# A change to a kernel

A Trainium2 kernel in raw Bass. Each change is traced through the code before it is run; then its result is given, and at the end why.

## The inputs

From the reference program:

~~~python
kernel_name = 'mk_perceiver_d2_seqx_r4_950e23'
~~~

The reference program's inputs, by name, type and shape:

~~~text
x: float32 [8, 64, 512]
ctx_512: float32 [8, 1601, 128]
L0_xattn_Wq: float32 [512, 512]
L0_xattn_Wkv_expand: float32 [1024, 128]
L0_xattn_Wout: float32 [512, 512]
L0_attn_w_qkv: float32 [512, 1536]
L0_attn_w_proj: float32 [512, 512]
L0_ffn_Wg: float32 [2, 512, 8]
L0_ffn_bg: float32 [2, 8]
L0_ffn_Wup: float32 [6, 512, 256]
L0_ffn_bup: float32 [6, 256]
L0_ffn_Wsw: float32 [6, 256, 256]
L0_ffn_bsw: float32 [6, 256]
L0_ffn_Wdn: float32 [6, 256, 512]
L0_ffn_bdn: float32 [6, 512]
L0_ffn_Wsu: float32 [512, 512]
L0_ffn_bsu: float32 [512]
L0_ffn_Wsa: float32 [256, 256]
L0_ffn_bsa: float32 [256]
L0_ffn_Wsd: float32 [512, 512]
L0_ffn_bsd: float32 [512]
L1_xattn_Wq: float32 [2048, 512]
L1_xattn_w_kc_q: float32 [16, 128, 384]
L1_xattn_w_kc_kv: float32 [16, 128, 128]
L1_xattn_W_qr: float32 [16, 384, 64]
L1_xattn_W_kr: float32 [16, 128, 64]
L1_xattn_Wo: float32 [512, 2048]
L1_attn_W_in: float32 [4384, 512]
L1_attn_conv_w: float32 [2304, 4]
L1_attn_conv_b: float32 [2304]
L1_attn_dt_bias: float32 [32]
L1_attn_A_log: float32 [32]
L1_attn_D_param: float32 [32]
L1_attn_norm_w: float32 [2048]
L1_attn_W_out: float32 [512, 2048]
L1_ffn_gate_w: float32 [512, 8]
L1_ffn_Wg: float32 [8, 512, 256]
L1_ffn_Wu: float32 [8, 512, 256]
L1_ffn_Wd: float32 [8, 256, 512]
L1_ffn_A: float32 [8, 512, 16]
L1_ffn_B: float32 [8, 16, 512]
~~~

## The kernel

This version passes the check below. Parts that the changes do not touch are left out, as marked.

~~~python
from contextlib import ExitStack
import numpy as np
import concourse.bass as bass
from concourse import mybir
F32 = mybir.dt.float32
F32R = mybir.dt.float32r
BF16 = mybir.dt.bfloat16
ALU = mybir.AluOpType
ACT = mybir.ActivationFunctionType
AX_X = mybir.AxisListType.X
P = 128
B, S, H = 8, 64, 512
T = B * S
# ... lines 14 to 22 left out
XH, XQ, XR = 16, 384, 64
QT = XQ // P
# ... lines 25 to 58 left out
CONSTANTS, CONSTANT_COLS = offsets([
    ("ident", P), ("mean", P), ("rope", P), ("causal", S), ("upto", S), ("after", P),
    ("cos_b", S), ("sin_b", S), ("cos_q", QT * S), ("sin_q", QT * S),
# ... lines 62 to 70 left out
def shape_constants():
# ... lines 72 to 96 left out
    tiles = lambda a: a.reshape(QT, P, S).transpose(1, 0, 2)
    own = query_order()
    by_source = np.concatenate([own[P:2 * P], own[:P], own[2 * P:]])
    put("cos_q", tiles(np.cos(fq)[own]))
# ... lines 101 to 113 left out
def lay_out(i):
# ... lines 115 to 167 left out
    to_rotary = i["L1_xattn_W_qr"][:, own, :].reshape(XH, QT, P, XR).transpose(0, 2, 1, 3).reshape(XH, P, QT * XR)
# ... lines 169 to 238 left out
def perceiver_stack(nc, x_in, ctx_first, ctx_in, weights, small_in, constants_in, rope_k_in, rotary_in_dram, x_out):
    starts = plan_starts()
    last_stage = LAST_STAGE
    with ExitStack() as held:
        def sb(name, shape, dt=F32, scope=None):
            return (scope or held).enter_context(nc.sbuf_tensor(name, shape, dt))
        def sem(name):
            return held.enter_context(nc.semaphore(name))
# ... lines 247 to 256 left out
        psum = held.enter_context(nc.psum_tensor("psum", [P, 8, 512], F32))
        def bank(k):
            return psum[:, k, :]
        def by_batch(ap):
            return ap.rearrange("p (b s) -> p b s", s=S)
# ... lines 262 to 293 left out
        with ExitStack() as scope:
# ... lines 295 to 297 left out
            logit_p = psum[:, 4, 0:32].rearrange("p (g e) -> p g e", g=G)
            gate_p = psum[:, 4, 32:288].rearrange("p (a g e) -> p a g e", a=8, g=G)
            sum_p = psum[:, 4, 288:292].rearrange("p (g o) -> p g o", g=G)
            pairs_p = psum[:, 5, :].rearrange("p (a g e j) -> p a g e j", a=2, g=G, e=NE)
# ... lines 302 to 317 left out
        with ExitStack() as scope:
            hk_pair = sb("hk_pair", [P, 2, 2, T], F32R, scope)
            by_sin, shift, rotary_q = xc, xc[:, QT, :], rstd
            turned = sb("turned", [P, 2, QT, T], F32, scope)
            rotary_w = sb("rotary_w", [P, ROTARY_HEADS, QT * XR + P], F32, scope)
# ... lines 323 to 398 left out
        q_halves_moved, q_rotary, q_rotary_in = sem("q_halves_moved"), sem("q_rotary"), sem("q_rotary_in")
# ... lines 400 to 402 left out
        q_by_cos, q_by_sin, q_rotated = sem("q_by_cos"), sem("q_by_sin"), sem("q_rotated")
# ... lines 404 to 537 left out
        def _(pool):
# ... lines 539 to 549 left out
            def context_steps(b, buffer, reused):
# ... lines 551 to 562 left out
                pool.tensor_tensor(kv[:, early, :], kv[:, early, :], kv_turn[:, early, :], ALU.add).then_inc(kv_half, 1)
                if reused:
                    pool.wait_ge(qu_low, 4 * b - 2)
                pool.tensor_tensor(kv[:, late, :], kv[:, late, :], kv_turn[:, late, :], ALU.add).then_inc(kv_step, 1)
# ... lines 567 to 589 left out
            def first_context_steps():
                half = CD // 2
                pool.wait_ge(ctx_loaded, 16)
                for a, tiles in enumerate((slice(0, 7), slice(7, KT))):
# ... lines 594 to 602 left out
                    pool.tensor_tensor(kv[:, tiles, :], kv[:, tiles, :], kv_turn[:, tiles, :], ALU.add
# ... lines 604 to 726 left out
        def pair_bank(h):
            return 1 if h % 2 == 0 else 5
# ... lines 729 to 746 left out
        def _(pe):
# ... lines 748 to 986 left out
            def two_tiles(n, slot, act, first_bank, signal, kts=FT):
                chunk_ready(n)
                wide(slot, 0, act, bank(first_bank), kts).then_inc(signal, 1)
                wide(slot, kts, act, bank(first_bank + 1), kts).then_inc(chunk_used, 1)
# ... lines 991 to 1051 left out
                    if norm is not None and m == FT - 1:
                        means(norm, (0, 1))
                    for k in range(2):
                        mm = product(bank(4 + m), quarter_tile(n + m // 2, 2 * (m % 2) + k),
                                     lambda part, k=k: mid_pairs[:, e % 2, part, k, :],
                                     stop=e == NE - 1 and k == 1)
                    if m % 2:
                        mm.then_inc(chunk_used, 1)
                    elif e == NE - 1:
                        mm.then_inc(mixed_out, 1)
            if runs("C"):
                layer_norm(2, 2)
            for p in range(2 if runs("C") else 0):
                if p:
                    second_opening()
                else:
                    n = up_chunk(0, 0, 0)
                    pe.wait_ge(setup, 10)
                    chunk_ready(n)
                    chunk_ready(n + 1)
                    normal_tiles(2, [(bank(0), lambda f: quarter_tile(n, f), chunk_used),
                                     (bank(1), lambda f: quarter_tile(n + 1, f), chunk_used),
                                     (bank(4)[0:NE, :], gate_tile(0), logits)])
                up_tile(p, 1, 0)
                turn_logits(p)
                if p:
                    up_tile(p, 1, 1)
                    second_products(p, 0)
                    up_tile(p, 2, 0)
                    turn_rows(p)
                    up_tile(p, 2, 1)
                    pe.wait_ge(hid_high, 2 * (NE + 1) + 2)
                else:
                    second_products(p, 0)
                    up_tile(p, 1, 1)
                    turn_rows(p)
                    pe.wait_ge(hid_high, 2 + 1)
                    up_tile(p, 2, 0)
                pe.wait_ge(rows_in, p + 1)
                for e in range(4):
                    spread_row(e, C_SPREAD_BANKS[e])
                second_products(p, 1)
                if p == 0:
                    up_tile(p, 2, 1)
                for m in (0, 3, 1, 2):
                    pe.wait_ge(spread_in, SPREAD_0[p] + (3, 5, 6, 4)[m])
                    pe.matmul(bank(4 + m), bias_r[:, m * P:(m + 1) * P], w_rows[:, :], start=True, stop=False)
                down_products(p, 0)
                for e in range(2, NE):
                    second_products(p, e)
                    if e < NE - 1:
                        up_tiles(p, e + 1)
                    down_products(p, e - 1)
                down_products(p, NE - 1, 3 if p else None)
            if runs("D"):
                layer_norm(3, 2)
                def head_states(h):
                    n = DB + 2 * h - 1
                    chunk_ready(n)
                    pe.wait_ge(hk_low, h)
                    wide(n % 2, 0, xn, bank(0)).then_inc(chunk_used, 1)
                def turn_keys(b, part, k_bank):
                    if isinstance(b, int) and b == 0:
                        pe.wait_ge(kv_step, 3)
                    elif part == 0:
                        pe.wait_ge(kv_half, b)
                    elif part == 2:
                        pe.wait_ge(kv_step, 3 * b + 3)
                    for k in range(*KEY_TILES[part]):
                        rows = P if k < KT - 1 else LASTK
                        at = (k - KEY_TILES[part][0]) * P
                        mm = pe.transpose(bank(k_bank)[:, at:at + rows], kv[0:rows, k, :],
                                          constant("ident", rows)[:, 0:rows])
                    mm.then_inc(keys_t, 1)
                def first_keys(part):
                    pe.wait_ge(keys_high, part) if part else pe.wait_ge(hk_low, XH)
                    turn_keys(0, part, KEYS_BANK)
                def head_queries(h):
                    n = query_chunk(h)
                    chunk_ready(n)
# ... lines 1132 to 1140 stand in the diff
                            first_keys(1)
                        if k == 1:
                            mm.then_inc(q_big, 1)
                            if h == XH - 1:
                                first_keys(2)
                    mm.then_inc(chunk_used, 1)
                def rotary_queries(h, k_bank=4):
                    slot = h % ROTARY_HEADS
                    if h in (0, 2, ROTARY_HEADS):
                        pe.wait_ge(rotary_loaded[(0, 2, ROTARY_HEADS).index(h)], 16)
                    if h:
                        pe.wait_ge(q_rotary_in, h)
                    pe.wait_ge(q_rotated, QT * h + QT)
                    for side in range(2):
                        pe.matmul(bank(k_bank)[side * XR:(side + 1) * XR, :], rotary_w[:, slot, side * XR:(side + 1) * XR],
                                  turned[:, h % 2, side, :], start=True, stop=False)
                    for side in range(2):
                        mm = pe.matmul(bank(k_bank)[side * XR:(side + 1) * XR, HALVES[side]],
                                       rotary_w[:, slot, 2 * XR:3 * XR], turned[:, h % 2, 2, HALVES[side]],
                                       start=False, stop=True)
                    mm.then_inc(q_rotary, 1)
                def latent_queries(h, k_bank=7):
                    pe.wait_ge(q_rotary_in, h + 1)
                    if h:
                        pe.wait_ge(q_lat_in, h + 1)
                    pe.matmul(bank(k_bank), rotary_w[:, h % ROTARY_HEADS, QT * XR:QT * XR + P], rotary_q[:, :],
                              start=True, stop=True).then_inc(q_lat, 1)
                for n in (DB, DB + 1):
                    chunk_ready(n)
                normal_tiles(3, [(bank(0), slot_tile(DB % 2, 0), chunk_used)],
                             [(bank(6), slot_tile((DB + 1) % 2, 0), chunk_used)])
                for h in range(XH):
                    head_queries(h)
                    if h == XH - 2:
                        first_keys(0)
                    if h == XH - 1:
                        first_keys(3)
                    if h:
                        rotary_queries(h - 1)
                    if h < XH - 2:
                        head_states(h + 2)
                    if h:
                        latent_queries(h - 1)
                def score_row(i, k, r, chunks=range(4)):
                    unit, buffer, keys = 8 * i + k, k % 2, (k // 4) % 2
                    if r == 0:
                        pe.wait_ge(qu_low, unit + 1)
                        if k % 4 == 0:
                            pe.wait_ge(keys_low, 4 * (2 * i + k // 4) + 4)
                    banks = row_banks(unit, r)
                    for c in chunks:
                        if isinstance(unit, int) and (unit, r) == (1, 0):
                            pe.wait_ge(exp_done, 6 if c < 3 else 9)
                        elif banks == (0, 1, 2, 3):
                            pe.wait_ge(exp_done, 6 * unit + 3 * r + (1, 1, 2, 3)[c])
                        elif r == 0 and c == 3:
                            pe.wait_ge(q_rotary_in, XH - 1)
                        elif r == 1 and c == 2:
                            pe.wait_ge(q_rotary_in, XH)
                        elif r == 1 and c == 3:
                            pe.wait_ge(q_lat_in, XH + 1)
                        product(bank(banks[c])[:, 0:402],
                                lambda part: q_pair[:, buffer, part, r * P:(r + 1) * P],
                                lambda part, c=c: kv_t[:, keys, part, 400 * c:400 * c + 402],
                                start=True, stop=True).then_inc(scored, 1)
                def turn_exp(i, k, q, k_bank):
                    if q == 0:
                        pe.wait_ge(exp_done, 6 * (8 * i + k) + 9)
                    for t in range(2 * q, min(2 * q + 2, KT)):
                        rows = P if t < KT - 1 else LASTK
                        for r in range(2):
                            at = (t % 2) * 256 + r * P
                            mm = pe.transpose(bank(k_bank)[0:rows, at:at + P],
                                              expo[:, k % 2, r, t * P:t * P + rows], constant("ident"))
                    mm.then_inc(exp_t, 1)
                def add_values(i, k, q):
                    unit, buffer = 8 * i + k, (k // 4) % 2
                    if q == 0:
                        if k % 4 == 0:
                            pe.wait_ge(values_split, 2 * i + k // 4 + 1)
                        pe.wait_ge(inverted, unit + 1)
                        pe.wait_ge(context_done, unit + 1)
                        for r in range(2):
                            pe.transpose(bank(6)[:, 256 + P * r:256 + P * r + P],
                                         sums[:, 1, r:r + 1].broadcast_to([P, P]), constant("ident"))
                    pe.wait_ge(exp_t_low, 7 * unit + q + 1)
                    for t in range(2 * q, min(2 * q + 2, KT)):
                        rows = P if t < KT - 1 else LASTK
                        cols = slice((t % 2) * 256, (t % 2) * 256 + 256)
                        mm = product(bank(6)[:, 0:256],
                                     lambda part, t=t, rows=rows: kv_pair[0:rows, buffer, part, t, :],
                                     lambda part, rows=rows, cols=cols: expo_t[0:rows, q % 4, part, cols],
                                     start=t == 0, stop=t == KT - 1)
                    if q == 6:
                        mm.then_inc(context_sum, 1)
                def value_latents(h, slot, buffer):
                    chunk_ready(D3B + h)
                    pe.wait_ge(ctx_low, h + 1)
                    return product(bank(buffer), tile_of(slot, 0), lambda part: ctx_pair[:, buffer, part, :],
                                   start=True, stop=True)
                def units(i, last):
                    for k in range(8):
                        unit, batch = 8 * i + k, turned_batch(i, k, last)
                        groups = context_groups(k, last)
                        per_values = {4: (1, 1, 1, 1), 5: (1, 2, 1, 1) if k % 4 == 0 else (2, 1, 1, 1), 6: (2, 2, 1, 1)
                                      }[len(groups)]
                        groups = iter(groups)
                        def turn(count):
                            for _ in range(count):
                                kind, q, k_bank, (before, n) = next(groups)
                                if before == "keys":
                                    pe.wait_ge(keys_low, 4 * batch + n + 1)
                                else:
                                    pe.wait_ge(exp_t_low, 7 * unit + n + 1)
                                if kind == "keys":
                                    turn_keys(batch, q, k_bank)
                                else:
                                    turn_exp(i, k, q, k_bank)
                        def turn_ahead(q):
                            if q == 0:
                                pe.wait_ge(exp_t_low, 7 * unit + 7)
                            if k < 7:
                                turn_exp(i, k + 1, q, TURN_BANKS[q])
                            elif not last:
                                turn_exp(i + 1, 0, q, TURN_BANKS[q])
                        if k < 7:
                            score_row(i, k + 1, 1)
                        elif not last:
                            score_row(i + 1, 0, 1)
                        if last and k == 7:
                            value_latents(0, D3B % 2, 0).then_inc(chunk_used, 1)
                        for q in range(4):
                            add_values(i, k, q)
                            turn(per_values[q])
                            if last and k == 7 and q == 0:
                                value_latents(1, (D3B + 1) % 2, 1).then_inc(lat_done, 1)
                        if k < 6:
                            score_row(i, k + 2, 0)
                        elif not last:
                            score_row(i + 1, k - 6, 0)
                        for q in range(3):
# ... lines 1282 to 1288 stand in the diff
                latent_queries(XH - 1, 3)
                score_row(0, 0, 1, range(2, 4))
                score_row(0, 1, 0)
                for q in range(3):
                    turn_exp(0, 0, q, TURN_BANKS[q])
                for i in range(B // 2 - 1):
                    units(i, False)
                units(B // 2 - 1, True)
                def latent_outputs(h, n, slot, first_tile, buffer, last=False):
                    chunk_ready(n)
                    pe.wait_ge(lat_low, h + 1)
                    for m in range(FT):
                        if isinstance(h, int) and h == 0 and m == 2:
                            pe.wait_ge(context_done, 4 * B + 1)
                            open_sums((2,))
                        if last and m == FT - 1:
                            means(4, (0,))
                        mm = product(bank(4 + m), tile_of(slot, first_tile + m),
                                     lambda part: lat_pair[:, buffer, part, :], stop=last)
                        if last and m < FT - 1:
                            mm.then_inc(d_out, 1)
                    mm.then_inc(chunk_used, 1)
                open_sums((0, 1, 3))
                latent_outputs(0, D3B + 1, (D3B + 1) % 2, 1, 0)
                def latent_head(h, j):
                    slot = (D3B + j) % 2
                    value_latents(h, slot, j % 2).then_inc(lat_done, 1)
                    latent_outputs(h - 1, D3B + h, slot, 1, 1 - j % 2)
                latent_head(2, 2)
                with pe.Fori(1, 7) as i:
                    for j in (1, 2):
                        latent_head(2 * i + j, j)
                latent_head(XH - 1, XH - 1)
                latent_outputs(XH - 1, D3B + XH, (D3B + XH) % 2, 0, (XH - 1) % 2, True)
            if runs("E"):
                layer_norm(4, 1)
                chunk_ready(EB)
                normal_tiles(4, [(bank(conv_bank(0, 0)), slot_tile(EB % 2, 0), bc_done),
                                 (bank(conv_bank(0, 1)), slot_tile(EB % 2, FT), chunk_used)])
                dt_w = small_at("dt_w").rearrange("p (k h) -> p k h", h=MH)
                for g in range(G):
                    for k in range(FT):
                        mm = pe.matmul(bank(2)[:, g * MH:(g + 1) * MH], xc[:, k, g * P:(g + 1) * P], dt_w[:, k, :],
                                       start=k == 0, stop=k == FT - 1)
                mm.then_inc(dt_done, 1)
                def state_scores():
                    pe.wait_ge(conv_silu, 2)
                    for g in range(G):
                        for half in range(2):
                            cols = slice((2 * g + half) * S, (2 * g + half + 1) * S)
                            mm = pe.matmul(bank(7)[half * S:(half + 1) * S, g * S:(g + 1) * S], bc_t[:, 0, cols],
                                           bc_t[:, 1, cols], start=True, stop=True)
                    mm.then_inc(g_done, 1)
                def inner_tiles(i):
                    chunk_ready(EB + 1 + 2 * i)
                    for m in range(2):
                        if i:
                            pe.wait_ge(conv_step, 6 * i + 3 * m + 3)
                        wide((EB + 1) % 2, FT * m, xn, bank(conv_bank(i + 1, m))).then_inc(chunk_used if m else xs_done, 1)
                def gate_tiles(i):
                    if i:
                        pe.wait_ge(gate_silu, 2 * i)
                    else:
                        pe.wait_ge(dt_step, 1)
                    two_tiles(EB + 2 + 2 * i, EB % 2, xn, 2, gate_done)
                def decay_sums(i):
                    if i:
                        pe.wait_ge(mixed, 2 * i)
                    else:
                        pe.wait_ge(g_masked, 1)
                    for half in range(2):
                        pe.wait_ge(decay_ready, 2 * i + half + 1)
                        pe.wait_ge(decay_low, 2 * i + half + 1)
                        for part in range(2):
                            mm = pe.matmul(bank(6 + half), after_r[:, :],
                                           decay_in[:, i % 2, part, 2 * half:2 * half + 2, :, :]
                                           .rearrange("p g h t -> p (g h t)"), start=part == 0, stop=part == 1)
                        mm.then_inc(decay_sum, 1)
                def turn_inner(i):
                    pe.wait_ge(conv_silu, 2 * i + 4)
# ... lines 1369 to 1426 left out
            if runs("F"):
# ... lines 1428 to 1466 left out
                def expert_f(e, n, slot):
                    pe.wait_ge(silu_done, 2 * (2 * NE + e))
                    two_tiles(n, slot, xn, 0, first)
                    pe.wait_ge(mid_low, 2 * (2 * NE + e))
                    two_tiles(n + 1, 1 - slot, xn, 2, second)
# ... lines 1472 to 1476 left out
        def _(act):
# ... lines 1478 to 1522 left out
            def attention_inverse(u):
# ... lines 1524 to 1527 left out
                act.activation(inv[:, :, :], psum[:, first:first + 2, 0:2 * P], ACT.Ln).then_inc(inv_log, 1)
# ... lines 1529 to 1618 left out
            if runs("D"):
                layer_norm(3)
                def latent_queries_in(h):
                    act.wait_ge(q_lat, h + 1)
                    act.copy(big[:, :].rearrange("p (b c) -> p b c", b=B)[:, :, h * S:(h + 1) * S],
                             by_batch(bank(7 if h < XH - 1 else 3))).then_inc(q_lat_in, 1)
# ... lines 1625 to 1627 left out
                def moved_halves(h):
# ... lines 1629 to 1631 left out
                    for to in range(2):
                        act.copy(shift[to * XR:(to + 1) * XR, :], bank(3)[(1 - to) * XR:(2 - to) * XR, :]
                                 ).then_inc(q_halves_moved, 1)
                def rotary_queries_in(h):
                    act.wait_ge(q_rotary, h + 1)
# ... lines 1637 to 1676 left out
                def exps(i, k, r, step):
                    buffer = k % 2
                    banks = row_banks(8 * i + k, r)
                    if step == 0:
                        act.wait_ge(max_done, 2 * (8 * i + k) + r + 1)
                        act.activation(expo[:, buffer, r, 0:800].rearrange("p (c n) -> p c n", c=2),
                                       psum[:, banks[0]:banks[0] + 2, 0:400], ACT.Exp, bias=neg_m[:, r:r + 1],
# ... lines 1684 to 1694 left out
                def head_context(h, buffer):
                    act.copy(by_batch(ctx_pair[:, buffer, 0, :]),
# ... lines 1697 to 1883 left out
        def _(dve):
# ... lines 1885 to 1923 left out
            def add_tile(m, k):
                dve.tensor_tensor(x[:, m, :], x[:, m, :], bank(k), ALU.add).then_inc(x_ready, 1)
# ... lines 1926 to 1950 left out
            def rope_parts(f):
                for side, (out, raw) in enumerate(((q_t[:, :], q_raw), (k_t[:, 0, :], k_raw))):
# ... lines 1953 to 1955 left out
                    for to, table in ((out, "cos_b"), (raw[:, :], "sin_b")):
                        dve.tensor_tensor(by_batch(to), by_batch(bank(side)), over_batches(constant(table)),
                                          ALU.mult).then_inc(rope_steps, 1)
            def rope_sums(f):
                for side, out in enumerate((q_t[:, :], k_t[:, 0, :])):
                    dve.wait_ge(qk_turned, 2 * f + side + 1)
                    dve.tensor_tensor(out, out, bank(side), ALU.add).then_inc(rope_steps, 1)
            def attention_shifts(u):
                dve.wait_ge(scores, u + 1)
                score_blocks = [psum[:, 3 + 2 * pair:5 + 2 * pair, 0:4 * S].rearrange("p h (c k) -> p h c k", k=S)
# ... lines 1966 to 1969 left out
                for pair in range(2):
                    heads = slice(2 * pair, 2 * pair + 2)
                    dve.wait_ge(maxed, 2 * u + pair + 1)
                    dve.tensor_tensor(prob[:, u % 2, heads, :, :], score_blocks[pair],
                                      neg_max[:, heads, :].unsqueeze(3).broadcast_to([P, 2, 4, S]), ALU.add
# ... lines 1975 to 2023 left out
            def take_top(value, count, weights_in):
# ... lines 2025 to 2031 left out
                step(dve.tensor_tensor(pairs_p[:, 0, :, :, :], pairs_p[:, 0, :, :, :], ties_s[:, :, :, :], ALU.add))
                step(dve.tensor_reduce(gate_p[:, 3, :, :], pairs_p[:, 0, :, :, :], AX_X, ALU.add))
# ... lines 2034 to 2043 left out
            def gate_c(p):
# ... lines 2045 to 2049 left out
                step(dve.tensor_tensor(gate_p[:, 0, :, :], logit_p, over_tokens, ALU.add))
                step(dve.tensor_reduce(gate_col[:, 0, :, :], gate_p[:, 0, :, :], AX_X, ALU.max))
                step(dve.tensor_tensor(gate_s[:, 0, :, :], logit_p, over_tokens, ALU.add))
# ... lines 2053 to 2055 left out
                step(dve.tensor_reduce(gate_col[:, 1, :, :], gate_p[:, 4, :, :], AX_X, ALU.add))
# ... lines 2057 to 2060 left out
            def gate_f():
# ... lines 2062 to 2065 left out
                step(dve.tensor_reduce(gate_col[:, 1, :, :], gate_p[:, 2, :, :], AX_X, ALU.add))
# ... lines 2067 to 2071 left out
                step(dve.tensor_reduce(sum_p, gate_p[:, 4, :, :], AX_X, ALU.add))
# ... lines 2073 to 2113 left out
                for m in range(2):
                    dve.wait_ge(mid_step, 4 * expert + m + 1)
                    dve.tensor_tensor(mid[:, m, :], mid[:, m, :], wide_w[:, 0, :], ALU.mult).then_inc(mid_step, 1)
                for m in range(2):
                    dve.wait_ge(mid_step, 4 * expert + m + 3)
                    dve.tensor_copy(mid_pairs[:, 0, 0, m, :], mid[:, m, :]).then_inc(mid_high, 1)
                for m in range(2):
                    dve.wait_ge(mid_high, 2 * expert + m + 1)
                    low(mid_pairs[:, 0, 1, m, :], mid[:, m, :], mid_pairs[:, 0, 0, m, :]).then_inc(mid_low, 1)
            def middle_f(e):
                expert = 2 * NE + e
                for m in range(2):
                    dve.wait_ge(silu_done, 2 * expert + m + 1)
                    dve.tensor_tensor(act_o[:, m, :], act_o[:, m, :], wide_w[:, e, :], ALU.mult).then_inc(mid_step, 1)
                for m in range(2):
                    dve.wait_ge(second, expert + 1) if m == 0 else dve.wait_ge(chunk_used, f_chunks(e)[1] + 1)
                    dve.wait_ge(mid_step, 4 * expert + m + 1)
                    dve.tensor_tensor(bank(2 + m), act_o[:, m, :], bank(2 + m), ALU.mult).then_inc(mid_step, 1)
                for m in range(2):
                    dve.wait_ge(mid_high, 2 * expert + m + 1)
                    low(mid_pairs[:, e % 2, 1, m, :], bank(2 + m), mid_pairs[:, e % 2, 0, m, :]).then_inc(mid_low, 1)
            def sum_ready(p, m, last_chunk):
                if p < 2 and m % 2 or m == FT - 1:
                    dve.wait_ge(chunk_used, last_chunk + (m + 1) // FT)
                else:
                    dve.wait_ge(mixed_out, 2 * p + (m // 2 if p < 2 else m) + 1)
            if runs("C"):
                layer_norm(2)
                bias_in = small_at("c_down_bias", W_ROWS)
                select_in()
                dve.tensor_copy(bias_r[:, :], bias_in).then_inc(bias_set, 1)
                dve.wait_ge(bias_set, 1)
                low(bias_r[64:W_ROWS, :], bias_in[64:W_ROWS, :], bias_r[64:W_ROWS, :])
                dve.memset(wide_w[:, GATED:NE, :], 1.0)
                for p in range(2):
                    hidden_low(p, 0)
                    gate_c(p)
                    products_c(p, 0)
                    rows_copy(p)
                    hidden_low(p, 1)
                    weighted_c(p, 0)
                    middle_low(p, 0)
                    for e in range(1, NE):
                        products_c(p, e)
                        weighted_c(p, e)
                        if e < NE - 1:
                            hidden_low(p, e + 1)
                        middle_low(p, e)
                        if p and e == 2:
                            for m in range(FT):
                                dve.tensor_tensor(x[:, m, :], x[:, m, :], xc[:, m, :], ALU.add).then_inc(x_kept, 1)
                    last_chunk = CB + C_CHUNKS * (p + 1) - 1
                    for m in range(FT):
                        sum_ready(p, m, last_chunk)
                        if p == 0:
                            dve.tensor_tensor(sq[:, m, :], xc[:, m, :], bank(4 + m), ALU.add).then_inc(second_in, 1)
                            if m:
                                dve.wait_ge(second_high, m)
                                low(xn[:, 1, m - 1, :], sq[:, m - 1, :], xn[:, 0, m - 1, :]).then_inc(second_low, 1)
                        else:
                            dve.wait_ge(x_kept, m + 1)
                            add_tile(m, 4 + m)
                    if p == 0:
                        dve.wait_ge(second_high, FT)
                        low(xn[:, 1, FT - 1, :], sq[:, FT - 1, :], xn[:, 0, FT - 1, :]).then_inc(second_low, 1)
            if runs("D"):
                layer_norm(3)
                cos_q = constant("cos_q").rearrange("p (k s) -> p k s", k=QT)
                sin_q = constant("sin_q").rearrange("p (k s) -> p k s", k=QT)
                def states_low(h):
                    dve.wait_ge(hk_high, h + 1)
                    low(hk_pair[:, h % 2, 1, :], bank(6 if h == 1 else 0), hk_pair[:, h % 2, 0, :]).then_inc(hk_low, 1)
                def two_tiles(ap):
                    return ap.rearrange("p k (b s) -> p k b s", s=S)
                def two_tables(ap):
                    return ap[:, 0:2, :].unsqueeze(2).broadcast_to([P, 2, B, S])
                def pair_by_sin(h):
                    dve.wait_ge(q_big, h + 1)
                    if h:
                        dve.wait_ge(q_rotated, QT * h - 1)
# ... lines 2194 to 2217 stand in the diff
                    pair_by_sin(h)
# ... lines 2219 to 2226 stand in the diff
                def keys_in(b, buffer, part, k_bank):
                    dve.wait_ge(keys_high, 5 * b + part + (1 if part < 3 else 2))
                    at, width = key_columns(part)
                    ins = low(kv_t[:, buffer, 1, at:at + width], bank(k_bank)[:, 0:width],
                              kv_t[:, buffer, 0, at:at + width])
                    if part == 3:
                        ins = low(kv_t[:, buffer, 1, CTX:CTX + 1], bank(k_bank)[:, width - 1:width],
                                  kv_t[:, buffer, 0, CTX:CTX + 1])
                    ins.then_inc(keys_low, 1)
                def unit_queries(i, k):
                    unit = 8 * i + k
                    dve.wait_ge(qu_high, unit + 1)
                    low(q_pair[:, k % 2, 1, :], big[:, bass.ds(256 * unit, 256)], q_pair[:, k % 2, 0, :]
                        ).then_inc(qu_low, 1)
                def half_max(i, k, r, half):
                    row = 2 * (8 * i + k) + r
                    banks = row_banks(8 * i + k, r)
                    first = banks[2 * half]
                    dve.wait_ge(scored, 4 * row + 2 * half + 2)
                    if banks[2 * half + 1] == first + 1:
                        dve.tensor_reduce(part_max[:, r, half:half + 1], psum[:, first:first + 2, 0:402],
                                          mybir.AxisListType.XY, ALU.max).then_inc(max_part, 1)
                    else:
                        dve.tensor_reduce(part_max[:, r, 2:3], bank(banks[3])[:, 0:402], AX_X, ALU.max)
                        dve.tensor_reduce(part_max[:, r, 1:2], bank(first)[:, 0:402], AX_X, ALU.max).then_inc(max_part, 1)
                def row_max(i, k, r):
                    half_max(i, k, r, 1)
                    dve.wait_ge(max_part, 2 * (2 * (8 * i + k) + r) + 2)
                    parts = 2 if row_banks(8 * i + k, r) == (0, 1, 2, 3) else 3
                    dve.tensor_reduce(neg_m[:, r:r + 1], part_max[:, r, 0:parts], AX_X, ALU.max, negate=True
                                      ).then_inc(max_done, 1)
                def row_scales(i, k):
                    unit = 8 * i + k
                    dve.wait_ge(exp_done, 6 * unit + 9)
                    dve.tensor_reduce(sums[:, 0, :], part_sum[:, k % 2, :, :], AX_X, ALU.add).then_inc(summed, 1)
                    dve.wait_ge(summed, unit + 1)
                    dve.reciprocal(sums[:, 1, :], sums[:, 0, :]).then_inc(inverted, 1)
                def exp_t_in(i, k, q, k_bank):
                    dve.wait_ge(exp_t_high, 7 * (8 * i + k) + q + 1)
                    rows, width = (P, 512) if q < 6 else (LASTK, 256)
                    low(expo_t[0:rows, q % 4, 1, 0:width], bank(k_bank)[0:rows, 0:width],
                        expo_t[0:rows, q % 4, 0, 0:width]).then_inc(exp_t_low, 1)
                def head_context(h, buffer):
                    dve.wait_ge(ctx_high, h + 1)
                    dve.tensor_tensor(by_batch(ctx_pair[:, buffer, 1, :]),
                                      big[:, :].rearrange("p (b c) -> p b c", b=B)[:, :, bass.ds(h * S, S)],
                                      by_batch(ctx_pair[:, buffer, 0, :]).bitcast(F32), ALU.subtract
                                      ).then_inc(ctx_low, 1)
                def latents_in(h, buffer):
                    dve.wait_ge(lat_high, h + 1)
                    low(lat_pair[:, buffer, 1, :], bank(buffer), lat_pair[:, buffer, 0, :]).then_inc(lat_low, 1)
                def units(i, last):
                    for k in range(8):
                        unit, batch = 8 * i + k, turned_batch(i, k, last)
                        groups = context_groups(k, last)
                        count = len(groups)
                        groups = iter(groups)
                        def turned_in(count):
                            for _ in range(count):
                                kind, q, k_bank, _ = next(groups)
                                if kind == "keys":
                                    keys_in(batch, 1 if k < 4 else 0, q, k_bank)
                                else:
                                    exp_t_in(i, k, q, k_bank)
                        second_row = (i, k + 1) if k < 7 else None if last else (i + 1, 0)
                        first_row = (i, k + 2) if k < 6 else None if last else (i + 1, k - 6)
                        exp_t_in(i, k, 2, TURN_BANKS[2])
                        if second_row is not None:
                            half_max(*second_row, 1, 0)
                            row_max(*second_row, 1)
                        ends = last and k == 7
                        if ends:
                            latents_in(0, 0)
                        turned_in(1)
                        if ends:
                            latents_in(1, 1)
                        if first_row is not None:
                            unit_queries(*first_row)
                        turned_in(count - 1)
                        if last and k >= 6:
# ... lines 2307 to 2338 left out
            if runs("E"):
                layer_norm(4)
                conv_w = small_at("conv_w")
                def convolve(v, tile, m):
                    acc = by_batch(conv_acc[:, m, :])
                    for t in range(CONV_K - 1):
# ... lines 2345 to 2350 left out
                        dve.scalar_tensor_tensor(out=acc[:, :, late:], in0=by_batch(bank(conv_bank(v, m)))[:, :, 0:S - late],
                                                 scalar=conv_w[:, w:w + 1], in1=acc[:, :, late:], op0=ALU.mult, op1=ALU.add
# ... lines 2353 to 2356 left out
                dve.tensor_copy(after_r[:, :], constant("after"))
                convolve(0, IT, 0)
                dve.wait_ge(dt_done, 1)
                dve.tensor_tensor(dt, heads(bank(2)[:, 0:G * MH]), small_at("dt_bias").unsqueeze(1).broadcast_to([P, G, MH]),
                                  ALU.add).then_inc(dt_step, 1)
# ... lines 2362 to 2368 left out
                dve.tensor_tensor(dt_s[:, 0, :], dt_s[:, 1, :], dt_s[:, 4, :], ALU.add).then_inc(dt_step, 1)
# ... lines 2370 to 2404 left out
                def outputs(i):
                    y = [psum[:, 4:6, G * S * m:G * S * (m + 1)].rearrange("p e (g t) -> p e g t", t=S) for m in range(2)]
                    dve.wait_ge(y_done, i + 1)
                    for m in range(2):
                        for half in range(2):
                            sums = bank(4 + half)[:, G * S * m:G * S * (m + 1)].rearrange("p (g t) -> p g t", t=S)
                            dve.scalar_tensor_tensor(out=sums, in0=by_parity(xs_t[:, i % 2, m, :], half),
                                                     scalar=small_at("skip")[:, 2 * i + m:2 * i + m + 1], in1=sums,
                                                     op0=ALU.mult, op1=ALU.add).then_inc(y_added, 1)
# ... lines 2414 to 2445 left out
                def squares_added(c):
                    for kk in range(2):
# ... lines 2448 to 2451 left out
                        else:
                            dve.wait_ge(sq_added, tile)
                            square = bank(4 + kk) if c >= 2 else y_sq[:, kk, :]
                            dve.tensor_tensor(sq_sum[:, :], sq_sum[:, :], square, ALU.add).then_inc(sq_added, 1)
# ... lines 2456 to 2471 left out
                for m in range(FT):
# ... lines 2473 to 2477 left out
                    dve.tensor_tensor(x[:, m, :], x[:, m, :], y_sum[:, m % 2, :], ALU.add).then_inc(x_ready, 1)
# ... lines 2479 to 2513 left out
~~~

## The check

Each version is built for the chip and then run in the instruction-level simulator with its race detector on. The run must end, and the outputs must be finite and agree with the reference within bounds. A version can fail by a data race, a semaphore race, a deadlock, NaN or inf, wrong values, a read of memory that it has not written, or a refusal by the build. The simulator fills memory that was never written with NaN and refuses most reads of bytes that still belong to an earlier tile.

## Change 1, to the kernel above

~~~diff
--- before.py
+++ after.py
@@ -1132,9 +1132,9 @@
                     pe.wait_ge(hk_low, h + 1)
                     for k in range(QT):
                         if k == 0 and h >= 2:
-                            pe.wait_ge(q_by_cos, 2 * (h - 2) + 1)
+                            pe.wait_ge(q_rotated, QT * (h - 2) + 2)
                         elif k == 2 and h:
-                            pe.wait_ge(q_by_cos, 2 * h)
+                            pe.wait_ge(q_rotated, QT * h)
                         mm = product(bank(pair_bank(h) + k if k < 2 else 3), tile_of(n % 2, k),
                                      lambda part: hk_pair[:, h % 2, part, :], start=True, stop=True)
                         if k == 0 and h == XH - 1:
@@ -1282,7 +1282,7 @@
                             add_values(i, k, 4 + q)
                             turn_ahead(q)
                 score_row(0, 0, 0)
-                pe.wait_ge(q_by_cos, 2 * XH - 1)
+                pe.wait_ge(q_rotated, QT * (XH - 1) + 2)
                 score_row(0, 0, 1, range(2))
                 pe.wait_ge(q_lat_in, XH)
                 rotary_queries(XH - 1, 7)
@@ -2194,24 +2194,25 @@
                     dve.tensor_tensor(two_tiles(by_sin[:, 0:2, :]), two_tiles(psum[:, pair_bank(h):pair_bank(h) + 2, :]), two_tables(sin_q),
                                       ALU.mult).then_inc(q_by_sin, 1)
                 def pair_by_cos(h):
-                    if h >= 2:
-                        dve.wait_ge(q_rotary, h - 1)
-                    dve.tensor_tensor(two_tiles(turned[:, h % 2, 0:2, :]), two_tiles(psum[:, pair_bank(h):pair_bank(h) + 2, :]), two_tables(cos_q),
+                    dve.tensor_tensor(two_tiles(psum[:, pair_bank(h):pair_bank(h) + 2, :]), two_tiles(psum[:, pair_bank(h):pair_bank(h) + 2, :]), two_tables(cos_q),
                                       ALU.mult).then_inc(q_by_cos, 1)
                 def last_by_cos(h):
                     dve.wait_ge(q_halves_moved, 2 * h + 2)
-                    dve.tensor_tensor(by_batch(turned[:, h % 2, 2, :]), by_batch(bank(3)),
+                    dve.tensor_tensor(by_batch(bank(3)), by_batch(bank(3)),
                                       over_batches(cos_q[:, 2, :]), ALU.mult).then_inc(q_by_cos, 1)
                 def last_by_sin(h):
                     if h:
                         dve.wait_ge(q_rotated, QT * h)
+                    dve.wait_ge(q_halves_moved, 2 * h + 2)
                     dve.tensor_tensor(by_batch(by_sin[:, 2, :]), by_batch(shift),
                                       over_batches(sin_q[:, 2, :]), ALU.mult).then_inc(q_by_sin, 1)
                 def rotated(h, k):
                     dve.wait_ge(q_by_cos, 2 * h + k // 2 + 1)
                     dve.wait_ge(q_by_sin, 2 * h + k // 2 + 1)
-                    tile = turned[:, h % 2, k, :]
-                    dve.tensor_tensor(tile, tile, by_sin[:, (1, 0, 2)[k], :], ALU.add).then_inc(q_rotated, 1)
+                    if k == 0 and h >= 2:
+                        dve.wait_ge(q_rotary, h - 1)
+                    dve.tensor_tensor(turned[:, h % 2, k, :], bank(pair_bank(h) + k if k < 2 else 3),
+                                      by_sin[:, (1, 0, 2)[k], :], ALU.add).then_inc(q_rotated, 1)
                 states_low(0)
                 states_low(1)
                 for h in range(XH):
@@ -2219,8 +2220,8 @@
                     pair_by_cos(h)
                     rotated(h, 0)
                     rotated(h, 1)
+                    last_by_sin(h)
                     last_by_cos(h)
-                    last_by_sin(h)
                     rotated(h, 2)
                     if h < XH - 2:
                         states_low(h + 2)
~~~

### Trace

1. The diff, hunk by hunk.
 - PE `head_queries`: the k == 0 wait becomes `q_rotated >= QT * (h - 2) + 2` and the k == 2 wait becomes `q_rotated >= QT * h`. These guard the banks of `pair_bank(h)` and bank 3.
 - PE before `score_row(0, 0, 1, range(2))`: the wait becomes `q_rotated >= QT * (XH - 1) + 2`.
 - DVE `pair_by_cos`: the output moves from `turned` to the pair of PSUM banks it reads, and its `q_rotary` wait goes.
 - DVE `last_by_cos`: the output moves to bank 3, in place.
 - DVE `last_by_sin`: gains `q_halves_moved >= 2 * h + 2`.
 - DVE `rotated`: reads the bank plus `by_sin` and writes `turned`; the `q_rotary` wait now stands at k == 0.
 - DVE loop: `last_by_sin(h)` comes before `last_by_cos(h)`.

2. Operand legality. `pair_by_cos` has one PSUM input and the SBUF table `cos_q`. `rotated` has one PSUM input, the bank, and `by_sin`, which is `xc` in SBUF. The Trainium skill's PSUM page allows VectorE one tensor input from PSUM and 4-byte writes; `psum` is F32. Both operations keep to that. `by_batch` and `two_tiles` give input and output the same shape, and in-place elements coincide exactly. No buffer grows.

3. Arithmetic. Before, tile k of `turned` was bank_k * cos_k, plus `by_sin[(1, 0, 2)[k]]`. Now bank_k holds bank_k * cos_k, and the same sine tile is added on the way to `turned`. `pair_by_sin(h)` must see the raw bank; it stands before `pair_by_cos(h)` in the loop. `last_by_sin` reads `shift`, not bank 3, so its exchange with `last_by_cos` changes no value.

4. Counts. With QT = 3, `q_rotated` after rotated(h, k) is 3h + k + 1. `q_by_cos` and `q_by_sin` still gain two per head, first the pair and then the last tile. rotated(0, 0) waits for 1 and 1, and rotated(0, 2) for 2 and 2. rotated(7, 0) waits for 15 and 15; rotated(15, 2) for 32 and 32. The new PSUM read-after-write is therefore behind a completed `q_by_cos`, and the sine read behind `q_by_sin`.

5. Does PE overwrite a pair bank before `rotated` has read it? Even heads use banks 1 and 2, odd heads 5 and 6. For h = 2 PE waits for 2, which is rotated(0, 1), the last reader of bank 2. For h = 8 it waits for 20, which is rotated(6, 1). For h = 15 it waits for 41, which is rotated(13, 1). The k = 1 matmul follows the same wait on PE. Closed by `QT * (h - 2) + 2`.

6. Bank 3. For h = 1 PE waits for 3, which is rotated(0, 2); for h = 15 it waits for 45, rotated(14, 2). ACT's reads of bank 3 in `moved_halves` precede that count, because `last_by_sin` and `last_by_cos` wait for both halves. `last_by_cos(h)` writes bank 3 in place after `q_halves_moved >= 2 * h + 2`, so neither the reads nor a bank collision with ACT remains. The matmul into bank 3 precedes the ACT copies; that ACT wait is left out, but this dependency is not changed.

7. Is `turned` overwritten while PE reads it? rotated(2, 0) waits for `q_rotary >= 1`, the end of `rotary_queries(0)`, which read `turned[:, 0]`. rotated(15, 0) waits for 14, the end of `rotary_queries(13)`. k = 1 and k = 2 follow that wait on the DVE queue. `pair_by_cos` no longer touches `turned`, so its missing wait is no loss.

8. Can the longer waits close a cycle? `head_queries(h)` at k = 2 needs rotated(h - 1, 2). That needs `q_rotary >= h - 2`, from `rotary_queries(h - 3)`, issued in PE trip h - 2, which is earlier. It also needs `moved_halves(h - 1)`, fed by bank 3 of trip h - 1. For h = 15: `rotary_queries(12)` stands in trip 13. rotated(h, 0) itself needs `rotary_queries(h - 2)`, in trip h - 1. No cycle appears. `last_by_sin`'s new wait is the one that `last_by_cos` already made slightly earlier; ACT cannot depend on `last_by_cos(h)`, since that waited for ACT before the change too.

9. The first score rows. `rotary_queries(XH - 1, 7)` and `latent_queries(XH - 1, 3)` place their results in 7 and 3. The row-1 chunks 0 and 1 are preceded by `q_rotated >= 47`, rotated(15, 1), which covers banks 5 and 6. Banks 1 and 2 last belonged to head 14; trip 15 already waited for 45. Bank 3 is written by `latent_queries(15, 3)` only after `rotary_queries(15, 7)` waited for 48. `row_banks` is left out, but every bank of the queries is covered by one of these counts.

10. The remaining new hazard is on DVE alone. `pair_by_sin(h)` reads the pair banks and `pair_by_cos(h)` overwrites them, with no wait on `q_by_sin` between. Can the write pass the read? The VectorE page measures stale reads for a same-engine read-after-write, and says in its queue account that VectorE is strict FIFO. Here the later instruction must stream its own input before it writes each element, and the earlier one has taken its input by then. A PSUM operand rules out the two-port modes, so no second port starts half-way through the banks.

11. Against step 10 stands `dve.wait_ge(q_rotated, QT * h - 1)` in `pair_by_sin`: it orders rotated(h - 1, 1)'s read of `by_sin` before a DVE overwrite, which is a wait for exactly such a hazard. That line may be caution or necessity. The Trainium skill does not say whether a write-after-read on one engine needs a semaphore. In the other direction, `half_max` lets one increment on its last reduce vouch for the earlier reduce, so in-order completion on DVE is relied upon. The data comes out right; only the detector's strictness is open.

12. Weighing. Cross-engine reuse of the pair banks, bank 3 and `turned` is covered by counts that match the first, middle and last trips, no cycle is found, and the operands are legal. The riskiest access is the in-place write of `pair_by_cos` behind `pair_by_sin`'s read; the FIFO order of `pair_by_sin(h)` before `pair_by_cos(h)` closes it for values. A pass is forecast, with a race report on that pair as the main alternative.

Verdict before the run: it passes the check (chance of passing: 62 in 100).

### Result

The version passed the check. It also gave the right result on a Trainium2 chip.

## Why change 1 passed

A near version failed with a data race:

~~~text
PsumBankConflict: PSUM bank conflict (core 0): PE WRITE(psum) and the earlier DVE READ(psum) both use PSUM bank 5, partitions 0-31, and nothing orders them: the earlier instruction is DVE instruction #483 and engine PE is only synchronized with DVE instructions through #482.
Prior Instruction I-13882 : DVE TensorTensor wait:S[q_rotary]>=14 out=[dt.float32@turned_set+1536:[[3072, 128], [1, 512]]] in=[dt.float32@psum_set+2560:[[4096, 128], [1, 512]], dt.float32@xc_set+512:[[2048, 128], [1, 512]]] op=AluOpType.add  update:S[q_rotated]++1
[cut]
~~~

From that version to this one:

~~~diff
--- before.py
+++ after.py
@@ -1283,5 +1283,5 @@
                             turn_ahead(q)
                 score_row(0, 0, 0)
-                pe.wait_ge(q_by_cos, 2 * XH - 1)
+                pe.wait_ge(q_rotated, QT * (XH - 1) + 2)
                 score_row(0, 0, 1, range(2))
                 pe.wait_ge(q_lat_in, XH)
~~~

After the change `rotated` reads `bank(pair_bank(h) + k if k < 2 else 3)`, so a bank is free only once `rotated` has read it. `q_by_cos` no longer shows that.

The near version broke at the hand-over to the scores. It kept `pe.wait_ge(q_by_cos, 2 * XH - 1)`, a count of 31, which `pair_by_cos(15)` gives. The refused read waits for `q_rotary` >= 14, writes `turned_set+1536` and reads `psum_set+2560`: `rotated(15, 0)` on bank 5. The message says PE knows DVE only through #482, and the read is #483. The PE write is likely a chunk of `score_row(0, 0, 1, range(2))`; the message does not name it, and `row_banks` is left out.

This version waits for `QT * (XH - 1) + 2` = 47, the increment of `rotated(15, 1)`, which reads bank 6 and stands behind `rotated(15, 0)`, the read of bank 5, on the DVE queue. The `head_queries` waits follow the same rule: 41 at h = 15 is `rotated(13, 1)`, and 45 is `rotated(14, 2)`.

The deciding rule is the PSUM page's, and the checker enforces it: order two engines by bank and quadrant. Here that takes the increment of the last reader.

The trace in hindsight. The forecast was right. Step 9 decided it, with 47 covering banks 5 and 6; the near message confirms that a PE write to bank 5 follows. Its claim for "every bank of the queries" cannot be checked without `row_banks`, since `score_row(0, 0, 0)` stands before the wait for 47 and its banks are not printed.

Step 10 misattributes: the VectorE page "says in its queue account that VectorE is strict FIFO". It does not; the TensorE and PSUM pages state it.

The checker accepted the write of `pair_by_cos`, in place on the banks it reads itself, behind the read of `pair_by_sin` with no semaphore between them; that settles step 11's doubt for this pair alone. The separate chip run gave the right result. Step 12 ranked that pair as riskiest, while the near version's race lay at step 9's wait. The counts 2, 20, 41, 45, 47 and 48 recompute.

To carry over. When an intermediate moves into the PSUM bank it came from, find the new last reader and check that each later writer of that bank on another engine, including the next phase's first, is ordered after that reader, for example by a wait for its increment or for that of a later compute instruction on its engine.
